# A change to a kernel

A Trainium2 kernel in raw Bass. Each change is traced through the code before it is run; then its result is given, and at the end why.

## The inputs

From the reference program:

~~~python
kernel_name = 'mk_gps_d1_gnn_r8_4bd44c'
~~~

The reference program's inputs, by name, type and shape:

~~~text
x: float32 [6250, 256]
src: int32 [206250]
dst: int32 [206250]
edge_type_16: int32 [206250]
L0_gnn_W_rel: float32 [16, 256, 256]
L0_gnn_W_self: float32 [256, 256]
L0_gnn_bias: float32 [256]
L0_mix_W_qkv: float32 [256, 768]
L0_mix_b_qkv: float32 [768]
L0_mix_W_out: float32 [256, 256]
L0_mix_b_out: float32 [256]
L0_ffn_sW1: float32 [256, 256]
L0_ffn_sb1: float32 [256]
L0_ffn_sW2: float32 [256, 128]
L0_ffn_sb2: float32 [128]
L0_ffn_sW3: float32 [128, 256]
L0_ffn_sb3: float32 [256]
L0_ffn_eW1: float32 [4, 256, 128]
L0_ffn_eb1: float32 [4, 128]
L0_ffn_eW2: float32 [4, 128, 64]
L0_ffn_eb2: float32 [4, 64]
L0_ffn_eW3: float32 [4, 64, 256]
L0_ffn_eb3: float32 [4, 256]
L0_ffn_gW: float32 [256, 4]
L0_ffn_gb: float32 [4]
~~~

## The kernel

This version passes the check below. Parts that the changes do not touch are left out, as marked.

~~~python
from contextlib import ExitStack
from math import ceil, floor, sqrt
import numpy as np
import concourse.bass as bass
from concourse import mybir
from concourse.alu_op_type import AluOpType as ALU
F32 = mybir.dt.float32
F16 = mybir.dt.float16
I32 = mybir.dt.int32
ACT = mybir.ActivationFunctionType
AX = mybir.AxisListType
P = 128
D = 256
H = D // P
R = 16
N = 6250
E = 206250
# ... lines 18 to 35 stand in the diff
CH = 7
NEB = -(-E // P)
RH = R // 4
REL_LOADS = H * R // RH
MS = 3
L1 = 1 + -(-(T - 1) // MS)
PS = 3
J2 = (T - L1) // 2
# ... lines 44 to 75 stand in the diff
    ctx = ExitStack()
    with ctx:
        def sb(name, shape, dt=F32):
            return ctx.enter_context(nc.sbuf_tensor(name, shape, dt))
        def sem(name):
            return ctx.enter_context(nc.semaphore(name))
# ... lines 82 to 90 left out
        ident = sb("ident", [P, P])
        iota16 = sb("iota16", [P, PAIRS], F16)
        group_c = sb("group_c", [P, 2 * BLOCKS + 1])
# ... lines 94 to 119 left out
        idx_t = sb("idx_t", [P, NG + GT, BLOCKS], I32)
        key_t = sb("key_t", [P, NG + GT, BLOCKS])
        hot_v = sb("hot_v", [P, BLOCKS])
# ... lines 123 to 125 left out
        hot = sb("hot", [P, OH, WMAX], F16)
# ... lines 127 to 132 left out
        (xn_m, xnt_m, k2, k2n, k4, q2, q4, q2n, q2nt, k2n_sum, k4_sum) = (work[:, j, :] for j in range(11))
# ... lines 134 to 140 left out
        gate = sb("gate", [P, 96])
# ... lines 142 to 148 left out
        tabc = (chunk(ring[:, :, :].rearrange("p a b -> p (a b)")[:, 4 * CH * D:6 * CH * D], 2 * D),
                chunk(work[:, 12:12 + CH, :].rearrange("p a b -> p (a b)").bitcast(F16), 2 * D))
# ... lines 151 to 165 stand in the diff
        wq_s = work[:, 6:12, :].rearrange("p (h c) d -> p h (c d)", h=H)
        bv_col = sb("bv_col", [P, H])
# ... lines 168 to 182 left out
        banks = [ctx.enter_context(nc.psum_tensor(f"bank{i}", [P, 512], F32)) for i in range(8)]
        GB = banks[4]
# ... lines 185 to 191 stand in the diff
            m_qtc m_q_out m_qt m_q2 m_q4 m_nb m_q2n m_sum m_in m_turned m_xnt m_xnt_out m_k m_k2 m_k2n m_k4
            m_used m_xn m_xh w16_ready w16_hi w16_lo mix_dve mix_act mix_pe p_in p_sd p_mix p_x1 p_ln p_xn2 p_xt
# ... lines 194 to 197 left out
        got = [sem(f"got{i}") for i in range(TB // RB)]
# ... lines 199 to 204 stand in the diff
        @block.sync
        def _(sp):
            sp.dma_start(rows, dst.rearrange("(r c) -> r c", c=ROW)).then_inc(s["rows_in"], 16)
            def ln_in(n, buf):
                c = 2 * n + buf
                own = xc[buf]
# ... lines 211 to 367 left out
        def _(pool):
            pool.memset(ones[:, :], 1.0).then_inc(s["idx_ready"], 1)
            pool.memset(zeros[:, :], 0.0).then_inc(s["idx_ready"], 1)
            pool.memset(hot_v[:, :], 1.0).then_inc(s["idx_ready"], 1)
            pool.memset(idx_t[:, NG:NG + GT, :], 0)
# ... lines 373 to 378 stand in the diff
                pool.tensor_tensor(tabc[buf][:, :, D:2 * D], xnc[buf], tabc[buf][:, :, 0:D], ALU.subtract)\
                    .then_inc(s["lo_ready"], 1)
# ... lines 381 to 387 stand in the diff
            pool.wait_ge(s["edges_pad"], 96)
# ... lines 389 to 396 stand in the diff
                ln_pool(k, 1)
            ln_pool(NC_P // 2, 0)
            pool.wait_ge(s["turned_s"], 5)
            for buf in range(2):
                pool.wait_ge(tab_out[buf], CHUNKS[buf] * 16)
            def indices(t, parity):
                pool.tensor_copy(idx_now[:, parity, :],
                                 idx_t[:, bass.ds(GT * t, GT), :].rearrange("p g b -> p (g b)"))\
                    .then_inc(s["idx_ready"], 1)
# ... lines 406 to 412 stand in the diff
                        indices(t + 1, 1 - parity)
                    if b % RB == 0 and (not isinstance(t, int) or t):
                        pool.wait_ge(s["blocks_used"], (t - 1) * TB + b + RB)
                        pool.sem_inc(s["batches"], 1)
                    pool.indirect_dma_start(ring[:, b, :], None, own,
                                            bass.IndirectOffsetOnAxis(ap=idx_now[:, parity, b:b + 1], axis=0),
                                            oob_is_err=False)\
                        .then_inc(got[b // RB], 16)
# ... lines 421 to 428 left out
            with pool.If(general > 0):
# ... lines 430 to 452 left out
                with pool.Fori(0, NG * PAIRS // P) as k:
                    pool.dma_start(gp_was, sums_d[bass.ds(k * P, P), :]).then_inc(s["gp_row_in"], 16)
                    pool.wait_ge(s["gp_row_made"], k + 1)
                    pool.sem_inc(s["batches"], 1)
                    pool.dma_start(sums_t[bass.ds(k * (2 * P), 2 * P), :].rearrange("(p a) d -> p a d", a=2),
# ... lines 458 to 471 stand in the diff
            with pool.If(general < 1):
                gather_all(table)
        @block.scalar
        def _(act):
# ... lines 476 to 504 left out
            act.wait_ge(s["edges_got"], 48)
            act.activation(srcf_g, src_g, ACT.Copy).then_inc(s["srcf_ready"], 1)
            ln_act(2, 0)
# ... lines 508 to 517 stand in the diff
                h, r0 = k * RH // R, k * RH % R
                act.wait_ge(rel_in[k % 2], (k // 2 + 1) * 16)
                act.activation(wr[:, 0, h, r0:r0 + RH, :], wstage[k % 2], ACT.Copy, scale=SCALE)\
# ... lines 521 to 534 stand in the diff
                if step == "xt":
# ... lines 536 to 538 left out
                    act.activation(xnt_m[:, 0:D], B7[:, 0:D], ACT.Copy, scale=1.0 / SCALE).then_inc(s["m_xh"], 1)
                elif step == "sq":
# ... lines 541 to 543 left out
                    act.activation(q2, B5[:, D:2 * D], ACT.Square, accum_out=stat[:, 3:4]).then_inc(s["m_q2"], 1)
                    act.activation(k2, B5[:, 0:D], ACT.Square, accum_out=stat[:, 0:1]).then_inc(s["m_k2"], 1)
                    act.wait_ge(s["m_q2"], m + 1)
                    act.activation(q4, q2, ACT.Square, accum_out=stat[:, 4:5]).then_inc(s["m_q4"], 1)
                    act.wait_ge(s["m_q4"], m + 1)
                    act.activation(stat[:, 5:6], stat[:, 4:5], ACT.Sqrt).then_inc(s["m_nb"], 1)
                elif step == "k4":
                    act.wait_ge(s["m_k2n"], m + 1)
                    act.activation(k4, k2n, ACT.Square).then_inc(s["m_k4"], 1)
                else:
                    act.wait_ge(s["m_qt"], m + 1)
# ... lines 555 to 561 stand in the diff
                act.activation(parts[:, 0, :, :], own[:, :, :], ACT.Copy, scale=SCALE)\
                    .then_inc(s["w16_hi"], 1)
                act.activation(parts[:, 2, :, :], own[:, :, :], ACT.Copy).then_inc(s["w16_hi"], 1)
            def g_and_m(t, ms, weights=False):
# ... lines 566 to 577 stand in the diff
            g_and_m(L1 - 1, (T - 3, T - 2, T - 1))
            act.wait_ge(s["mix_dve"], 3)
            act.activation(pcol[:, 4:6], pcol[:, 0:2], ACT.Sqrt).then_inc(s["mix_act"], 1)
            def p_act(p, step):
# ... lines 582 to 598 left out
                elif step == "exp":
                    act.wait_ge(s["p_max"], p + 1)
                    act.activation(gate[:, 4:8], gate[:, 0:4], ACT.Exp, bias=stat[:, 8:9],
                                   accum_out=stat[:, 9:10]).then_inc(s["p_exp"], 1)
# ... lines 603 to 612 left out
            STEPS = ["sd", "xt", "exp", "h1s", "exp2", "h1e", "h2"]
# ... lines 614 to 626 stand in the diff
                g_and_p(2 * j + L1, 0, PS * j)
                g_and_p(2 * j + (L1 + 1), 1, PS * j)
# ... lines 629 to 631 left out
        def _(dve):
            chain = {"n": 0}
            def link(ins):
                chain["n"] += 1
                ins.then_inc(s["dve_c"], 1)
                dve.wait_ge(s["dve_c"], chain["n"])
            def ln_dve(n, buf):
                c = 2 * n + buf
                last = isinstance(n, int) and c == NC_P - 1
                dve.wait_ge(x_in[buf], (n + 1 + last) * 16)
                K = 2 * CH + 1
                base = c * K
# ... lines 644 to 649 left out
                dve.wait_ge(s["dve_p"], base + 2 * CH)
# ... lines 651 to 653 left out
                dve.wait_ge(s["dve_p"], base + 2 * CH + 1)
                if not isinstance(n, int) or n:
                    dve.wait_ge(s["lo_ready"], c - 1)
                for j in range(CH):
# ... lines 658 to 698 stand in the diff
            ln_dve(2, 1)
# ... lines 700 to 702 left out
            link(dve.tensor_tensor(nxt_f, nxt, rows, ALU.subtract))
            link(dve.tensor_reduce(ec[0:ROWS, 0:1], nxt_f, AX.X, ALU.min))
            dve.tensor_scalar(bad[0:ROWS, 0:1], ec[0:ROWS, 0:1], 0.0, None, ALU.is_lt).then_inc(s["bad_ready"], 1)
            dve.wait_ge(s["flag_sum"], 1)
            link(dve.tensor_reduce(flag_f[:, :], banks[2][0:1, 0:4], AX.X, ALU.add))
# ... lines 708 to 717 stand in the diff
            dve.wait_ge(s["prep_dve"], 2)
            dve.wait_ge(s["lo_ready"], NC_P)
            def weights_dve(step):
                if step < REL_LOADS:
                    h, r0 = step * RH // R, step * RH % R
                    dve.wait_ge(s["prep_act"], 2 * step + 2)
                    dve.scalar_tensor_tensor(wr[:, 1, h, r0:r0 + RH, :].rearrange("p r d -> p (r d)"),
                                             wstage[step % 2].rearrange("p r d -> p (r d)"), SCALE,
                                             wr[:, 0, h, r0:r0 + RH, :].rearrange("p r d -> p (r d)"),
                                             ALU.mult, ALU.subtract).then_inc(s["rel_lo"], 1)
# ... lines 728 to 759 left out
                else:
                    k = step - (REL_LOADS + H + 3)
                    own, parts = ((wkq, wkq16), (wown, wown16))[k]
                    dve.wait_ge(s["w16_hi"], 2 * k + 2)
                    dve.scalar_tensor_tensor(parts[:, 1, :, :].rearrange("p h c -> p (h c)"),
                                             own[:, :, :].rearrange("p h c -> p (h c)"), SCALE,
                                             parts[:, 0, :, :].rearrange("p h c -> p (h c)"),
                                             ALU.mult, ALU.subtract).then_inc(s["w16_lo"], 1)
            def keys(t, b0, b1, n):
                for g in range(b0 // BLOCKS, (b1 - 1) // BLOCKS + 1):
                    lo, hi = max(b0, g * BLOCKS), min(b1, (g + 1) * BLOCKS)
                    own = key_t[:, bass.ds(GT * t + g, 1), lo - g * BLOCKS:hi - g * BLOCKS]
                    ins = dve.tensor_copy(key_now[:, lo:hi], own.rearrange("p o b -> p (o b)"))
                ins.then_inc(s["keys_ready"], 1)
                dve.wait_ge(s["keys_ready"], n)
            def one_hot(t, b):
                lo, hi = WIN[b % BLOCKS]
                w = (hi - lo) * R
                if b >= OH or not isinstance(t, int) or t:
                    dve.wait_ge(s["blocks_used"], t * TB + b - OH + 1)
                dve.tensor_scalar(hot[:, b % OH, 0:w], iota16[:, lo * R:hi * R], key_now[:, b:b + 1],
                                  hot_v[:, b % BLOCKS:b % BLOCKS + 1], ALU.is_equal, ALU.mult)\
                    .then_inc(s["hot_ready"], 1)
            def next_hot(t, b):
                if b == 0:
                    keys(t, AHEAD, TB, 2 * t + 2)
                if b == TB - AHEAD:
                    keys(t + 1, 0, AHEAD, 2 * t + 3)
                if b < TB - AHEAD:
# ... lines 789 to 801 stand in the diff
                if not isinstance(t, int) or t:
                    dve.wait_ge(s["u_out"], t * 16)
                dve.scalar_tensor_tensor(u_g[:, :], GB[:, D:2 * D], 0.0, x_g[:, :], ALU.max, ALU.add)\
                    .then_inc(s["u_half"], 1)
                dve.wait_ge(s["u_half"], t + 1)
                dve.tensor_tensor(u_g[:, :], u_g[:, :], GB[:, 0:D], ALU.add).then_inc(s["u_ready"], 1)
            NM = 6
            def m_dve(m, step, k=0, mask=False):
# ... lines 810 to 840 left out
                else:
# ... lines 842 to 845 left out
                    dve.tensor_tensor(k4_sum, k4_sum, k4, ALU.add).then_inc(s["m_sum"], 1)
            M_AT = {1: "xt", 2: "xn", 4: "k", 9: "sum"}
            WEIGHTS_AT = [0, 1, 2, 3, 4, 5, 6, 7, 8, 9, 11, 12, 14, 15, 16]
            def g_and_m(t, ms, u_late=True, weights=False):
                for b in range(TB):
                    next_hot(t, b)
                    if b == U_AT and u_late:
# ... lines 853 to 859 stand in the diff
                        elif not isinstance(m, int) or m < T - 1:
# ... lines 861 to 871 stand in the diff
                with dve.Fori(0, NEB) as k:
# ... lines 873 to 947 left out
            def p_dve(p, step):
# ... lines 949 to 1000 left out
                elif step == "h2g":
                    dve.wait_ge(s["p_h2"], 3 * p + 3)
                    dve.wait_ge(s["p_wb"], p + 1)
                    dve.tensor_tensor(h2g, h2, B7[:, 0:D], ALU.mult).then_inc(s["p_h2g"], 1)
                elif step == "out":
# ... lines 1006 to 1008 left out
                    dve.tensor_tensor(o_p, x1, B5[:, 0:D], ALU.add).then_inc(s["p_out"], 1)
            STEPS = ["x1", "xn2", "max", "gate", "gate2", "wt", "h2g", "out"]
            def g_and_p(t, half, p0, at=DVE_AT, u_late=True):
                for b in range(TB):
                    slot = half * TB + b
# ... lines 1014 to 1027 stand in the diff
                g_and_p(2 * j + L1, 0, PS * j)
                g_and_p(2 * j + (L1 + 1), 1, PS * j)
# ... lines 1030 to 1032 left out
            assert pchain["n"] == NPC
        @block.tensor
        def _(pe):
# ... lines 1036 to 1048 stand in the diff
                turn(k, srcf_g, banks[k])
            pe.wait_ge(s["edges_kf"], 1)
            for k in range(5):
                if 5 + k >= 8:
                    pe.wait_ge(s["turned_s"], 5 + k - 8 + 1)
# ... lines 1054 to 1056 left out
            pe.wait_ge(s["turned_s"], 5)
            mm(banks[2][0:1, 0:4], ones[:, 0:1], bad[:, :], start=True, stop=True).then_inc(s["flag_sum"], 1)
            pe.wait_ge(s["flag_ready"], 1)
            pe.wait_ge(s["turned_k"], 5)
            def weights_pe(step):
                if step == 0:
                    pe.wait_ge(s["mixing_in"], 3 * 16)
                    for hc in range(H):
                        for hr in range(H):
                            last = nc.tensor.transpose(B5[:, hc * D + hr * P:hc * D + (hr + 1) * P],
# ... lines 1067 to 1069 left out
                elif step == 1:
# ... lines 1071 to 1075 left out
                    for k in range(H):
                        last = mm(B7[:, 0:D], bvb[:, k, :], wo_s[:, k, :], start=(k == 0), stop=(k == H - 1))
                    last.then_inc(s["mixw_pe"], 1)
                else:
                    pe.wait_ge(s["mix_dve"], 1)
                    mm(B6[:, :], zeros[:, 0:P], zeros[:, :], start=True, stop=True).then_inc(s["mixw_pe"], 1)
                    pe.wait_ge(s["bias_parts"], 3 * 16)
                    pe.wait_ge(s["rel_lo"], REL_LOADS)
# ... lines 1084 to 1110 stand in the diff
                if not isinstance(t, int) or t:
                    pe.wait_ge(s["u_ready"], t)
                mm(GB[:, :], ones16[:, :], bias16[:, 2 * D:4 * D], start=True, stop=False)
                for h in range(H):
# ... lines 1115 to 1125 stand in the diff
                last.then_inc(s["w_done"], 1)
            def m_pe(m, step, k):
                later = not isinstance(m, int) or m > 0
                if step == "xt":
# ... lines 1130 to 1132 left out
                    for h in range(H):
                        last = nc.tensor.transpose(B7[:, h * P:(h + 1) * P], xn_m[k][:, h * P:(h + 1) * P], ident[:, :])
                    last.then_inc(s["m_turned"], 1)
                elif step == "kq":
# ... lines 1137 to 1140 left out
                    for h in range(H):
                        for w, part in ((0, 0), (1, 0), (2, 1)):
                            last = mm(B5[:, :], xnt_m[:, part * D + h * P:part * D + (h + 1) * P],
                                      wkq16[:, w, h, :], start=False, stop=(h == H - 1 and w == 2))
                    last.then_inc(s["m_k"], 1)
                elif step == "sum":
                    pe.wait_ge(s["m_k2n"], m + 1)
                    for h in range(H):
                        last = mm(B6[:, h * D:(h + 1) * D], xn_m[k][:, h * P:(h + 1) * P], k2n, start=False, stop=True,
                                  skip_group_check=True)
                    last.then_inc(s["m_used"], 1)
                else:
                    pe.wait_ge(s["m_q2n"], m + 1)
                    for h in range(H):
# ... lines 1155 to 1161 stand in the diff
                    if before and b == 0:
# ... lines 1163 to 1169 stand in the diff
                with pe.Fori(0, NEB) as k:
                    pe.wait_ge(s["gp_key"], k + 1)
                    mm(banks[0][:, 0:P], gp_keys, ident[:, :], start=True, stop=True).then_inc(s["gp_wide"], 1)
# ... lines 1173 to 1198 left out
            def p_pe(p, step):
# ... lines 1200 to 1236 left out
                elif step == "l2":
# ... lines 1238 to 1245 left out
                    for e in range(EX):
                        o = (e % 2) * EH2
                        last = mm(B6[o:o + EH2, (1 + e // 2) * P:(2 + e // 2) * P], ew2[:, e, :], h1[:, H + e, :],
                                  start=True, stop=True)
                    last.then_inc(s["p_l2"], 1)
                elif step == "l3":
# ... lines 1252 to 1254 left out
                    for j in range(H):
                        last = mm(B5[:, 0:D], h2g[:, j * P:(j + 1) * P], ew3[:, j, :], start=False, stop=(j == H - 1))
                    last.then_inc(s["p_l3"], 1)
            STEPS = ["mix", "xt", "l1", "wt", "l2", "l3"]
            def g_and_p(t, half, p0, at=PE_AT, before=True):
# ... lines 1260 to 1266 stand in the diff
                        relations(t - 1)
            g_and_p(L1, 0, 0, PE_AT_0, before=False)
            g_and_p(L1 + 1, 1, 0, PE_AT_0)
            with pe.Fori(1, J2) as j:
                g_and_p(2 * j + L1, 0, PS * j)
# ... lines 1272 to 1280 left out
def consts():
    ident = np.eye(P, dtype=np.float32)
    iota = np.tile(np.arange(PAIRS, dtype=np.float16), (P, 1))
# ... lines 1284 to 1297 left out
def kernel(**inputs):
# ... lines 1299 to 1302 left out
    for name, a in [(n, inputs[n]) for n in _INS] + list(consts().items()):
        a = np.ascontiguousarray(a)
        arrays[name] = a
        args.append(nc.dram_tensor(name, a.shape, mybir.dt.from_np(a.dtype), kind="ExternalInput").ap())
    args.append(nc.dram_tensor("out", (N, D), F32, kind="ExternalOutput").ap())
# ... lines 1308 to 1310 left out
~~~

## The check

Each version is built for the chip and then run in the instruction-level simulator with its race detector on. The run must end, and the outputs must be finite and agree with the reference within bounds. A version can fail by a data race, a semaphore race, a deadlock, NaN or inf, wrong values, a read of memory that it has not written, or a refusal by the build. The simulator fills memory that was never written with NaN and refuses most reads of bytes that still belong to an earlier tile.

## Change 1, to the kernel above

~~~diff
--- before.py
+++ after.py
@@ -18,18 +18,24 @@
 T = -(-N // P)
 TAIL = N - (T - 1) * P
 NP = T * P
-GN = 64
+GN = 128
 GT = P // GN
 NG = T * GT
 PAIRS = GN * R
 DEG = E / N
-BLOCKS = 18
+FWD, BWD = 18, 17
+BLOCKS = FWD + BWD
 CAP = BLOCKS * P
+HALF = FWD * P
+HALVES = 2 * T
+MASKED = HALF - 5 * P
+FAR = 2.0 ** 20
 TB = GT * BLOCKS
 BANK_N = 32
 ROWS, ROW = 125, E // 125
 EPAD = E + CAP
 PADDST = 8191
+PAD_EDGES = ceil((NP - N) * DEG)
 SCALE = 64.0
 EPS_LN, EPS_DIV, EPS_NORM = 1e-5, 1e-7, 1e-12
 Z = 4.3
@@ -44,32 +50,43 @@
 EX, EH1, EH2 = 4, 128, 64
 BIAS = 4 * D + EX
 POST_C = 16 + P * H + 1 + P
-RB = 6
+RB = 5
 OH = 12
 U_AT = 3
 AHEAD = 8
 MSLOT = TB // MS
 PSLOT = 2 * TB // PS
-PE_AT = ((0, 1, 3, 10, 12, 17), (0, 9, 10, 16, 18, 22), (0, 9, 10, 16, 18, 22))
+PE_AT = ((0, 1, 3, 10, 12, 17), (0, 9, 10, 16, 18, 21), (0, 9, 10, 16, 18, 21))
 ACT_AT = ((1, 2, 5, 5, 7, 8, 13), (2, 9, 11, 12, 13, 14, 19), (2, 9, 11, 12, 13, 14, 19))
-DVE_AT = ((0, 2, 4, 6, 8, 10, 14, 18), (1, 4, 10, 11, 14, 16, 20, 23), (1, 4, 10, 11, 14, 16, 20, 23))
-PE_AT_0 = ((5, 11, 13, 18, 20, 23),) + PE_AT[1:]
+DVE_AT = ((0, 2, 4, 6, 8, 10, 14, 18), (1, 4, 10, 11, 14, 16, 20, 22), (1, 4, 10, 11, 14, 16, 20, 22))
+PE_AT_0 = ((5, 11, 13, 18, 20, 22),) + PE_AT[1:]
 ACT_AT_0 = ((7, 11, 13, 13, 14, 15, 21),) + ACT_AT[1:]
-DVE_AT_0 = ((6, 9, 13, 13, 15, 18, 22, 23),) + DVE_AT[1:]
+DVE_AT_0 = ((6, 9, 13, 13, 15, 18, 21, 22),) + DVE_AT[1:]
+def reach(b):
+    lo = floor(P * b / DEG - Z * sqrt((DEG - 1) * P * b / DEG) / DEG)
+    hi = ceil(P * (b + 1) / DEG + Z * sqrt((DEG - 1) * P * (b + 1) / DEG) / DEG) + 1
+    return max(lo, 0), min(hi, GN)
+GP_FWD, GP_BWD = 0, FWD + 1
+GP_HALF = GN // 8
 def windows():
-    out = []
-    for b in range(BLOCKS):
-        lo = floor(P * b / DEG - Z * sqrt((DEG - 1) * P * b / DEG) / DEG)
-        hi = ceil(P * (b + 1) / DEG + Z * sqrt((DEG - 1) * P * (b + 1) / DEG) / DEG) + 1
-        if b < 2 * (GN // 8):
-            lo, hi = min(lo, 8 * (b // 2)), max(hi, 8 * (b // 2) + 8)
-        out.append((max(lo, 0), min(hi, GN)))
+    out = [reach(b) for b in range(FWD)]
+    for b in range(BWD):
+        lo, hi = reach(BWD - 1 - b)
+        out.append((GN - hi, GN - lo))
+    for first, base in ((GP_FWD, 0), (GP_BWD, GN // 2)):
+        for b in range(GP_HALF):
+            n, (lo, hi) = base + 8 * (b // 2), out[first + b]
+            out[first + b] = (min(lo, n), max(hi, n + 8))
     return out
 WIN = windows()
 W16_ACT_AT = (12, 14)
 WMAX = max(hi - lo for lo, hi in WIN) * R
-LAST0 = max(b for b, (lo, hi) in enumerate(WIN) if lo < BANK_N)
-FIRST1 = min(b for b, (lo, hi) in enumerate(WIN) if hi > BANK_N)
+QUARTERS = GN // BANK_N
+IN_QUARTER = [[b for b, (lo, hi) in enumerate(WIN) if lo < (q + 1) * BANK_N and hi > q * BANK_N]
+              for q in range(QUARTERS)]
+FIRST = [bs[0] for bs in IN_QUARTER]
+LAST = [bs[-1] for bs in IN_QUARTER]
+assert FIRST[2] > LAST[0] + 1 and FIRST[3] > LAST[1] + 1 and FIRST[0] == 0 and LAST[3] == TB - 1
 def build(nc, x, src, dst, etype, w_rel, w_self, g_bias, w_qkv, b_qkv, w_out, b_out, s_w1, s_b1,
           s_w2, s_b2, s_w3, s_b3, e_w1, e_b1, e_w2, e_b2, e_w3, e_b3, g_w, g_b,
           c_ident, c_iota, c_group, c_post, c_pad, out):
@@ -151,15 +168,18 @@
         rows = ring_f[0:ROWS, 3 * CH * D:3 * CH * D + ROW].bitcast(I32)
         nxt = ring_f[0:ROWS, 3 * CH * D + ROW:3 * CH * D + 2 * ROW].bitcast(I32)
         wr_f = wr[:, :, :, :, :].rearrange("p a b c d -> p (a b c d)").bitcast(F32)
-        src_g, dst_g, typ_g = (wr_f[0:NG, j * CAP:(j + 1) * CAP].bitcast(I32) for j in range(3))
-        key_g, srcf_g = (wr_f[0:NG, j * CAP:(j + 1) * CAP] for j in (3, 4))
+        src_g, dst_g, typ_g = (wr_f[0:HALVES, j * HALF:(j + 1) * HALF].bitcast(I32) for j in range(3))
+        key_g, srcf_g = (wr_f[0:HALVES, j * HALF:(j + 1) * HALF] for j in (3, 4))
+        places = wr_f[:, 5 * HALF:5 * HALF + HALF - MASKED]
         wstage = (work[:, 12:12 + RH, :], work[:, 12 + RH:12 + 2 * RH, :])
         st = sb("st", [P, CH, 6])
         mv = sb("mv", [P, CH, 2])
         rstd = sb("rstd", [P, CH])
         ec = sb("ec", [P, 8])
         ei = sb("ei", [P, 2], I32)
-        rfb = sb("rfb", [ROWS, NG])
+        rfb = sb("rfb", [ROWS, HALVES])
+        half_c = sb("half_c", [P, 8])
+        win = sb("win", [P, 4, FWD])
         bad = sb("bad", [P, 4])
         wvt_s = work[:, 2:4, :]
         wo_s = work[:, 4:6, :]
@@ -185,7 +205,7 @@
         B5, B6, B7 = banks[5:8]
         names = """search_in consts_in x_in0 x_in1 weights_in mixing_in bias_in rel_in0 rel_in1 pad_made edges_pad
             rows_in next_in ln_done sd_ready xn_ready hi_ready lo_ready tab_out0 tab_out1 rf_ready rf_wide
-            row_ready row_got start_ready edges_got edges_kf srcf_ready turned turned_k turned_s prep_dve
+            row_ready row_got start_ready spans_ready places_made edges_got edges_kf srcf_ready turned turned_k turned_s prep_dve
             prep_act rel_lo mixw_pe idx_ready keys_ready hot_ready blocks_used hi_done lo_done w_done xg_in
             u_half u_ready u_out bias_parts batches bad_ready flag_sum flag_ready gp_clear gp_in0 gp_in1 gp_in2
             gp_key gp_wide gp_made gp_got gp_sum gp_new gp_out gp_row_in gp_row_made gp_row_out gp_done dve_g
@@ -199,6 +219,8 @@
         block = ctx.enter_context(nc.Block())
         def chunk_rows(c):
             return slice(c * CH * P, (c + 1) * CH * P)
+        def turned_part(k):
+            return [(o, (4 * k, min(4, n - 4 * k))) for o, n in enumerate((FWD, BWD))]
         NC_P = T // CH
         CHUNKS = (NC_P - NC_P // 2, NC_P // 2)
         assert NC_P == 7
@@ -373,6 +395,8 @@
             pool.memset(bad[:, :], 0.0).then_inc(s["idx_ready"], 1)
             pool.memset(gate[:, :], 1.0).then_inc(s["idx_ready"], 1)
             pool.memset(eps_ln[:, :], EPS_LN).then_inc(s["idx_ready"], 1)
+            pool.iota(places, [[1, HALF - MASKED]], base=MASKED, channel_multiplier=0,
+                      allow_small_or_imprecise_dtypes=True).then_inc(s["places_made"], 1)
             def ln_pool(n, buf):
                 c = 2 * n + buf
                 pool.wait_ge(s["hi_ready"], c + 1)
@@ -381,7 +405,7 @@
             pool.wait_ge(s["row_ready"], 1)
             pool.indirect_dma_start(key_g[:, 0:ROW].bitcast(I32), None,
                                     dst.rearrange("(r c) -> r c", c=ROW),
-                                    bass.IndirectOffsetOnAxis(ap=ei[0:NG, 0:1], axis=0),
+                                    bass.IndirectOffsetOnAxis(ap=ei[0:HALVES, 0:1], axis=0),
                                     bounds_check=ROWS - 1, oob_is_err=False).then_inc(s["row_got"], 16)
             ln_pool(0, 0)
             ln_pool(0, 1)
@@ -389,8 +413,8 @@
             pool.wait_ge(s["start_ready"], 1)
             for full, own in ((dst_p, dst_g), (src_p, src_g), (typ_p, typ_g)):
                 pool.indirect_dma_start(own, None,
-                                        full[0:(EPAD // CAP) * CAP].rearrange("(r c) -> r c", c=CAP),
-                                        bass.IndirectOffsetOnAxis(ap=ei[0:NG, 1:2], axis=1),
+                                        full[0:(EPAD // HALF) * HALF].rearrange("(r c) -> r c", c=HALF),
+                                        bass.IndirectOffsetOnAxis(ap=ei[0:HALVES, 1:2], axis=1),
                                         bounds_check=E, oob_is_err=False).then_inc(s["edges_got"], 16)
             with pool.Fori(1, NC_P // 2) as k:
                 ln_pool(k, 0)
@@ -406,7 +430,7 @@
             def gather(t, parity, own):
                 pool.wait_ge(s["idx_ready"], t + 7)
                 for b in range(TB):
-                    if b == BLOCKS:
+                    if b == FWD:
                         if not isinstance(t, int) or t:
                             for r in range(TB // RB):
                                 pool.wait_ge(got[r], t * (RB * 16))
@@ -458,14 +482,17 @@
                                    gp_parts).then_inc(s["gp_row_out"], 16)
                     pool.wait_ge(s["gp_row_out"], k * 16 + 16)
                     pool.sem_inc(s["batches"], 1)
-                blocks8 = idx_t[:, 0:NG, 0:2 * (GN // 8)].rearrange("p g (c a) -> p g c a", a=2)
-                pool.iota(blocks8, [[2 * PAIRS, NG], [2 * P, GN // 8], [1, 2]], base=0, channel_multiplier=2)
-                pool.iota(key_t[:, 0:NG, 0:2 * (GN // 8)].rearrange("p g (c a) -> p g c a", a=2),
-                          [[0, NG], [P, GN // 8], [0, 2]], base=0, channel_multiplier=1,
-                          allow_small_or_imprecise_dtypes=True)
-                pool.memset(idx_t[:, 0:NG, 2 * (GN // 8):BLOCKS], 0)
-                pool.memset(key_t[:, 0:NG, 2 * (GN // 8):BLOCKS], -1.0)
-                pool.memset(hot_v[:, 0:2 * (GN // 8):2], SCALE)
+                for first, base in ((GP_FWD, 0), (GP_BWD, GN // 2)):
+                    own = slice(first, first + GP_HALF)
+                    pool.iota(idx_t[:, 0:NG, own].rearrange("p g (c a) -> p g c a", a=2),
+                              [[2 * PAIRS, NG], [2 * P, GP_HALF // 2], [1, 2]], base=2 * R * base,
+                              channel_multiplier=2)
+                    pool.iota(key_t[:, 0:NG, own].rearrange("p g (c a) -> p g c a", a=2),
+                              [[0, NG], [P, GP_HALF // 2], [0, 2]], base=R * base, channel_multiplier=1,
+                              allow_small_or_imprecise_dtypes=True)
+                    pool.memset(hot_v[:, first:first + GP_HALF:2], SCALE)
+                pool.memset(idx_t[:, 0:NG, GP_FWD + GP_HALF:GP_BWD], 0)
+                pool.memset(key_t[:, 0:NG, GP_FWD + GP_HALF:GP_BWD], -1.0)
                 pool.drain().then_inc(s["gp_done"], 1)
                 pool.wait_ge(s["gp_done"], 1)
                 gather_all(sums_t)
@@ -508,10 +535,11 @@
             ln_act(2, 1)
             for k in range(5):
                 act.wait_ge(s["turned"], k + 1)
-                b0, nb = 4 * k, min(4, BLOCKS - 4 * k)
-                act.activation(idx_t[:, 0:NG, b0:b0 + nb].rearrange("p g b -> p b g"),
-                               banks[k][:, 0:nb * P].rearrange("p (b c) -> p b c", c=P)[:, :, 0:NG], ACT.Copy)\
-                    .then_inc(s["turned_s"], 1)
+                for o, (b0, nb) in turned_part(k):
+                    last = act.activation(idx_t[:, 0:NG, o * FWD + b0:o * FWD + b0 + nb].rearrange("p g b -> p b g"),
+                                          banks[k][:, 0:nb * P].rearrange("p (b c) -> p b c", c=P)
+                                          [:, :, o * T:(o + 1) * T], ACT.Copy)
+                last.then_inc(s["turned_s"], 1)
             ln_act(NC_P // 2, 0)
             act.wait_ge(s["turned_k"], 5)
             for k in range(REL_LOADS):
@@ -521,14 +549,14 @@
                     .then_inc(s["prep_act"], 1)
                 act.activation(wr[:, 2, h, r0:r0 + RH, :], wstage[k % 2], ACT.Copy)\
                     .then_inc(s["prep_act"], 1)
-            def hi_part(t, g, q):
-                n0 = g * GN + q * BANK_N
-                act.wait_ge(s["blocks_used"], t * TB + g * BLOCKS + (LAST0, BLOCKS - 1)[q] + 1)
-                if g + q == 0 and (not isinstance(t, int) or t):
+            def hi_part(t, q):
+                n0 = q * BANK_N
+                act.wait_ge(s["blocks_used"], t * TB + LAST[q] + 1)
+                if q == 0 and (not isinstance(t, int) or t):
                     act.wait_ge(s["w_done"], t)
                 for h in range(H):
                     act.activation(s_hi[:, h, :, n0:n0 + BANK_N],
-                                   banks[2 * q + h][:, :].rearrange("p (n r) -> p r n", r=R),
+                                   banks[2 * (q % 2) + h][:, :].rearrange("p (n r) -> p r n", r=R),
                                    ACT.Copy, scale=1.0 / SCALE).then_inc(s["hi_done"], 1)
             def m_act(m, step):
                 later = not isinstance(m, int) or m > 0
@@ -555,7 +583,7 @@
                     if later:
                         act.wait_ge(s["m_q_out"], m * 16)
                     act.activation(q2nt, B7[:, D:2 * D], ACT.Copy).then_inc(s["m_qtc"], 1)
-            M_AT = {1: "xt", 3: "sq", 7: "k4", 11: "qt"}
+            M_AT = {1: "xt", 3: "sq", 7: "k4", 10: "qt"}
             def w16_act(k):
                 own, parts = ((wkq, wkq16), (wown, wown16))[k]
                 act.wait_ge(s["w16_ready"], k + 1)
@@ -566,12 +594,10 @@
                 for b in range(TB):
                     if weights and b in W16_ACT_AT:
                         w16_act(W16_ACT_AT.index(b))
-                    if b % MSLOT in M_AT and ms[b // MSLOT] is not None:
+                    if b < MS * MSLOT and b % MSLOT in M_AT and ms[b // MSLOT] is not None:
                         m_act(ms[b // MSLOT], M_AT[b % MSLOT])
-                    if b % BLOCKS == LAST0:
-                        hi_part(t, b // BLOCKS, 0)
-                    if b % BLOCKS == BLOCKS - 1:
-                        hi_part(t, b // BLOCKS, 1)
+                    if b in LAST:
+                        hi_part(t, LAST.index(b))
             g_and_m(0, (None, None, 0), weights=True)
             with act.Fori(1, L1 - 1) as t:
                 g_and_m(t, (MS * t - 2, MS * t - 1, MS * t))
@@ -614,13 +640,11 @@
             def g_and_p(t, half, p0, at=ACT_AT):
                 for b in range(TB):
                     slot = half * TB + b
-                    for k, a in enumerate(at[slot // PSLOT]):
+                    for k, a in enumerate(at[slot // PSLOT] if slot < PS * PSLOT else ()):
                         if slot % PSLOT == a:
                             p_act(p0 + slot // PSLOT, STEPS[k])
-                    if b % BLOCKS == LAST0:
-                        hi_part(t, b // BLOCKS, 0)
-                    if b % BLOCKS == BLOCKS - 1:
-                        hi_part(t, b // BLOCKS, 1)
+                    if b in LAST:
+                        hi_part(t, LAST.index(b))
             g_and_p(L1, 0, 0, ACT_AT_0)
             g_and_p(L1 + 1, 1, 0, ACT_AT_0)
             with act.Fori(1, J2) as j:
@@ -658,41 +682,67 @@
                     ins = dve.tensor_scalar(xnc[buf][:, j, :], xc[buf][:, j, :], mv[:, j, 0:1], rstd[:, j:j + 1],
                                             ALU.subtract, ALU.mult)
                 ins.then_inc(s["xn_ready"], 1)
-            first_node = group_c[0:NG, 2 * BLOCKS:2 * BLOCKS + 1]
+            hv = slice(0, HALVES)
+            first_col = group_c[hv, 2 * BLOCKS:2 * BLOCKS + 1]
+            is_bwd, anchor, base_node, shift, span = (half_c[hv, j:j + 1] for j in range(5))
             dve.wait_ge(s["rows_in"], 16)
-            dve.tensor_copy(rfb[:, :], rows[:, 0:1].to_broadcast([ROWS, NG])).then_inc(s["rf_ready"], 1)
+            dve.tensor_copy(rfb[:, :], rows[:, 0:1].to_broadcast([ROWS, HALVES])).then_inc(s["rf_ready"], 1)
             ln_dve(0, 0)
             dve.wait_ge(s["search_in"], 32)
             dve.wait_ge(s["idx_ready"], 6)
+            link(dve.tensor_scalar(is_bwd, first_col, float(T * GN), None, ALU.is_ge))
+            link(dve.scalar_tensor_tensor(anchor, is_bwd, float(-(T - 1) * GN), first_col, ALU.mult, ALU.add))
+            link(dve.scalar_tensor_tensor(base_node, is_bwd, float(-T * GN), first_col, ALU.mult, ALU.add))
+            link(dve.tensor_scalar(shift, ident[hv, HALVES - 1:HALVES], float(PAD_EDGES), None, ALU.mult))
+            link(dve.scalar_tensor_tensor(shift, is_bwd, float(-BWD * P), shift, ALU.mult, ALU.add))
             dve.wait_ge(s["rf_wide"], 1)
-            link(dve.tensor_scalar(rfb[0:NG, 0:NG], banks[0][0:NG, 0:NG], first_node, None, ALU.is_lt, ALU.add,
-                                   accum_out=ec[0:NG, 1:2]))
-            link(dve.tensor_scalar(rfb[0:NG, 0:ROWS - NG], banks[0][0:NG, NG:ROWS], first_node, None, ALU.is_lt,
-                                   ALU.add, accum_out=ec[0:NG, 2:3]))
-            link(dve.tensor_tensor(ec[0:NG, 3:4], ec[0:NG, 1:2], ec[0:NG, 2:3], ALU.add))
-            link(dve.tensor_scalar(ec[0:NG, 4:5], ec[0:NG, 3:4], -1.0, 0.0, ALU.add, ALU.max))
-            dve.tensor_copy(ei[0:NG, 0:1], ec[0:NG, 4:5]).then_inc(s["row_ready"], 1)
+            link(dve.tensor_scalar(rfb[hv, hv], banks[0][hv, hv], anchor, None, ALU.is_lt, ALU.add,
+                                   accum_out=ec[hv, 1:2]))
+            link(dve.tensor_scalar(rfb[hv, 0:ROWS - HALVES], banks[0][hv, HALVES:ROWS], anchor, None, ALU.is_lt,
+                                   ALU.add, accum_out=ec[hv, 2:3]))
+            link(dve.tensor_tensor(ec[hv, 3:4], ec[hv, 1:2], ec[hv, 2:3], ALU.add))
+            link(dve.tensor_scalar(ec[hv, 4:5], ec[hv, 3:4], -1.0, 0.0, ALU.add, ALU.max))
+            dve.tensor_copy(ei[hv, 0:1], ec[hv, 4:5]).then_inc(s["row_ready"], 1)
             ln_dve(0, 1)
             dve.wait_ge(s["row_got"], 16)
             row_f = srcf_g[:, 0:ROW]
             link(dve.tensor_copy(row_f, key_g[:, 0:ROW].bitcast(I32)))
-            link(dve.tensor_scalar(key_g[:, 0:ROW], row_f, first_node, None, ALU.is_lt, ALU.add,
-                                   accum_out=ec[0:NG, 5:6]))
-            dve.scalar_tensor_tensor(ei[0:NG, 1:2], ec[0:NG, 4:5], float(ROW), ec[0:NG, 5:6], ALU.mult, ALU.add)\
+            link(dve.tensor_scalar(key_g[:, 0:ROW], row_f, anchor, None, ALU.is_lt, ALU.add,
+                                   accum_out=ec[hv, 5:6]))
+            link(dve.scalar_tensor_tensor(ec[hv, 6:7], ec[hv, 4:5], float(ROW), ec[hv, 5:6], ALU.mult, ALU.add))
+            dve.tensor_scalar(ei[hv, 1:2], ec[hv, 6:7], shift, 0.0, ALU.add, ALU.max)\
                 .then_inc(s["start_ready"], 1)
             ln_dve(1, 0)
             ln_dve(1, 1)
+            fwd_lo, fwd_hi = group_c[hv, 0:FWD], group_c[hv, BLOCKS:BLOCKS + FWD]
+            bwd_lo, bwd_hi = group_c[hv, FWD:BLOCKS], group_c[hv, BLOCKS + FWD:2 * BLOCKS]
+            for j, (fwd, bwd, none) in enumerate(((fwd_lo, bwd_lo, -FAR), (fwd_hi, bwd_hi, FAR))):
+                link(dve.tensor_tensor(win[hv, 2 + j, 0:BWD], bwd, fwd[:, 0:BWD], ALU.subtract))
+                link(dve.scalar_tensor_tensor(win[hv, j, 0:BWD], win[hv, 2 + j, 0:BWD], is_bwd, fwd[:, 0:BWD],
+                                              ALU.mult, ALU.add))
+                link(dve.scalar_tensor_tensor(win[hv, j, BWD:FWD], is_bwd, none, fwd[:, BWD:FWD], ALU.mult, ALU.add))
+            link(dve.memset(half_c[hv, 4:5], FAR))
+            dve.wait_ge(s["spans_ready"], 1)
+            link(dve.tensor_tensor(half_c[0:T, 5:7], banks[7][0:T, 0:2], ec[0:T, 4:6], ALU.subtract))
+            link(dve.scalar_tensor_tensor(half_c[0:T, 7:8], half_c[0:T, 5:6], float(ROW), half_c[0:T, 6:7], ALU.mult,
+                                          ALU.add))
+            link(dve.tensor_scalar(half_c[0:T, 7:8], half_c[0:T, 7:8], float(-BWD * P), None, ALU.add))
+            link(dve.scalar_tensor_tensor(half_c[0:T, 4:5], ident[0:T, T - 1:T], float(PAD_EDGES), half_c[0:T, 7:8],
+                                          ALU.mult, ALU.add))
+            link(dve.tensor_scalar(bad[0:T, 2:3], half_c[0:T, 4:5], float(MASKED), None, ALU.is_lt))
+            link(dve.tensor_scalar(bad[0:T, 3:4], half_c[0:T, 4:5], float(HALF), None, ALU.is_gt))
+            dve.wait_ge(s["places_made"], 1)
+            link(dve.tensor_scalar(places[hv, :], places[hv, :], span, FAR, ALU.is_ge, ALU.mult))
             dve.wait_ge(s["edges_got"], 48)
             rel = dst_g.bitcast(F32)
-            link(dve.tensor_scalar(rel, dst_g, first_node, None, ALU.subtract))
-            dve.scalar_tensor_tensor(key_g, rel, float(R), typ_g, ALU.mult, ALU.add).then_inc(s["edges_kf"], 1)
+            link(dve.tensor_scalar(rel, dst_g, base_node, None, ALU.subtract))
+            link(dve.scalar_tensor_tensor(key_g, rel, float(R), typ_g, ALU.mult, ALU.add))
+            dve.tensor_tensor(key_g[:, MASKED:HALF], key_g[:, MASKED:HALF], places[hv, :], ALU.add)\
+                .then_inc(s["edges_kf"], 1)
             in_block = rel.rearrange("p (b c) -> p b c", c=P)
-            link(dve.tensor_tensor(gate[0:NG, 0:BLOCKS], in_block[:, :, P - 1], group_c[0:NG, BLOCKS:2 * BLOCKS],
-                                   ALU.is_ge))
-            link(dve.tensor_tensor(gate[0:NG, BLOCKS:2 * BLOCKS], in_block[:, :, 0], group_c[0:NG, 0:BLOCKS],
-                                   ALU.is_lt))
-            link(dve.tensor_reduce(bad[0:NG, 1:2], gate[0:NG, 0:2 * BLOCKS], AX.X, ALU.add))
-            link(dve.tensor_scalar(bad[0:NG, 2:3], rel[:, CAP - 1:CAP], float(GN), None, ALU.is_lt))
+            link(dve.tensor_tensor(gate[hv, 0:FWD], in_block[:, :, P - 1], win[hv, 1, :], ALU.is_ge))
+            link(dve.tensor_tensor(gate[hv, FWD:2 * FWD], in_block[:, :, 0], win[hv, 0, :], ALU.is_lt))
+            link(dve.tensor_reduce(bad[hv, 1:2], gate[hv, 0:2 * FWD], AX.X, ALU.add))
             ln_dve(2, 0)
             dve.wait_ge(s["xn_ready"], NC_P - 2)
             dve.memset(xc[0][96:P, CH - 1, :], 0.0).then_inc(s["pad_made"], 1)
@@ -708,10 +758,11 @@
             dve.tensor_copy(flag[:, :], flag_f[:, :]).then_inc(s["flag_ready"], 1)
             for k in range(5):
                 dve.wait_ge(s["turned"], 5 + k + 1)
-                b0, nb = 4 * k, min(4, BLOCKS - 4 * k)
-                dve.tensor_copy(key_t[:, 0:NG, b0:b0 + nb].rearrange("p g b -> p b g"),
-                                banks[(5 + k) % 8][:, 0:nb * P].rearrange("p (b c) -> p b c", c=P)[:, :, 0:NG])\
-                    .then_inc(s["turned_k"], 1)
+                for o, (b0, nb) in turned_part(k):
+                    last = dve.tensor_copy(key_t[:, 0:NG, o * FWD + b0:o * FWD + b0 + nb].rearrange("p g b -> p b g"),
+                                           banks[(5 + k) % 8][:, 0:nb * P].rearrange("p (b c) -> p b c", c=P)
+                                           [:, :, o * T:(o + 1) * T])
+                last.then_inc(s["turned_k"], 1)
             dve.wait_ge(s["turned_k"], 5)
             dve.memset(gate[:, :], 1.0).then_inc(s["prep_dve"], 1)
             dve.memset(key_t[:, NG:NG + GT, :], -1.0).then_inc(s["prep_dve"], 1)
@@ -789,13 +840,13 @@
                     one_hot(t, b + AHEAD)
                 else:
                     one_hot(t + 1, b + AHEAD - TB)
-            def lo_part(t, g, q):
-                n0 = g * GN + q * BANK_N
+            def lo_part(t, q):
+                n0 = q * BANK_N
                 for h in range(H):
-                    dve.wait_ge(s["hi_done"], (4 * t + 2 * g + q) * H + h + 1)
+                    dve.wait_ge(s["hi_done"], (QUARTERS * t + q) * H + h + 1)
                     dve.scalar_tensor_tensor(
                         s_lo[:, h, :, n0:n0 + BANK_N], s_hi[:, h, :, n0:n0 + BANK_N], -SCALE,
-                        banks[2 * q + h][:, :].rearrange("p (n r) -> p r n", r=R), ALU.mult, ALU.add)\
+                        banks[2 * (q % 2) + h][:, :].rearrange("p (n r) -> p r n", r=R), ALU.mult, ALU.add)\
                         .then_inc(s["lo_done"], 1)
             def u_part(t):
                 dve.wait_ge(s["w_done"], t + 1)
@@ -853,7 +904,7 @@
                         u_part(t - 1)
                     if weights and b in WEIGHTS_AT:
                         weights_dve(WEIGHTS_AT.index(b))
-                    if b % MSLOT in M_AT and ms[b // MSLOT] is not None:
+                    if b < MS * MSLOT and b % MSLOT in M_AT and ms[b // MSLOT] is not None:
                         m = ms[b // MSLOT]
                         if M_AT[b % MSLOT] != "xn":
                             m_dve(m, M_AT[b % MSLOT], mask=isinstance(m, int) and m == T - 1)
@@ -861,11 +912,9 @@
                             m_dve(m + 1, "xn", (b // MSLOT + 1) % MS)
                     if weights and b == (MS - 1) * MSLOT - 1:
                         m_dve(0, "xn", MS - 1)
-                    if b % BLOCKS == LAST0 + 1:
-                        lo_part(t, b // BLOCKS, 0)
-                    if b == BLOCKS:
-                        lo_part(t, 0, 1)
-                lo_part(t, 1, 1)
+                    if b - 1 in LAST:
+                        lo_part(t, LAST.index(b - 1))
+                lo_part(t, QUARTERS - 1)
             dve.wait_ge(s["consts_in"], 32)
             general = dve.value_load(flag[0:1, 0:1])
             with dve.If(general > 0):
@@ -1014,14 +1063,12 @@
                     next_hot(t, b)
                     if b == U_AT and u_late:
                         u_part(t - 1)
-                    for k, a in enumerate(at[slot // PSLOT]):
+                    for k, a in enumerate(at[slot // PSLOT] if slot < PS * PSLOT else ()):
                         if slot % PSLOT == a:
                             p_dve(p0 + slot // PSLOT, STEPS[k])
-                    if b % BLOCKS == LAST0 + 1:
-                        lo_part(t, b // BLOCKS, 0)
-                    if b == BLOCKS:
-                        lo_part(t, 0, 1)
-                lo_part(t, 1, 1)
+                    if b - 1 in LAST:
+                        lo_part(t, LAST.index(b - 1))
+                lo_part(t, QUARTERS - 1)
             g_and_p(L1, 0, 0, DVE_AT_0, u_late=False)
             g_and_p(L1 + 1, 1, 0, DVE_AT_0)
             with dve.Fori(1, J2) as j:
@@ -1036,13 +1083,16 @@
             mm = nc.tensor.matmul
             pe.wait_ge(s["search_in"], 32)
             pe.wait_ge(s["rf_ready"], 1)
-            mm(banks[0][0:NG, 0:ROWS], rfb[:, 0:NG], ident[0:ROWS, 0:ROWS], start=True, stop=True)\
+            mm(banks[0][0:HALVES, 0:ROWS], rfb[:, 0:HALVES], ident[0:ROWS, 0:ROWS], start=True, stop=True)\
                 .then_inc(s["rf_wide"], 1)
+            pe.wait_ge(s["start_ready"], 1)
+            mm(banks[7][0:T, 0:2], ident[0:HALVES, T:HALVES], ec[0:HALVES, 4:6], start=True, stop=True)\
+                .then_inc(s["spans_ready"], 1)
             def turn(k, source, bank):
-                for j in range(min(4, BLOCKS - 4 * k)):
+                for j in range(min(4, FWD - 4 * k)):
                     b = 4 * k + j
-                    last = nc.tensor.transpose(bank[:, j * P:j * P + NG], source[:, b * P:(b + 1) * P],
-                                               ident[0:NG, 0:NG])
+                    last = nc.tensor.transpose(bank[:, j * P:j * P + HALVES], source[:, b * P:(b + 1) * P],
+                                               ident[0:HALVES, 0:HALVES])
                 last.then_inc(s["turned"], 1)
             pe.wait_ge(s["srcf_ready"], 1)
             for k in range(5):
@@ -1084,27 +1134,24 @@
                     pe.wait_ge(s["weights_in"], 8 * 16)
                     pe.wait_ge(s["w16_lo"], 2)
             def agg(t, b):
-                g, bb = b // BLOCKS, b % BLOCKS
-                lo, hi = WIN[bb]
+                lo, hi = WIN[b]
                 if b % RB == 0:
                     pe.wait_ge(got[b // RB], (t + 1) * RB * 16)
-                n_before = 4 * t + 2 * g
-                if bb == 0 and (b or not isinstance(t, int) or t):
-                    pe.wait_ge(s["lo_done"], (n_before - 1) * H)
-                if bb == FIRST1 and (b >= BLOCKS or not isinstance(t, int) or t):
-                    pe.wait_ge(s["lo_done"], n_before * H)
+                if b in FIRST:
+                    q = FIRST.index(b)
+                    if q >= 2 or not isinstance(t, int) or t:
+                        pe.wait_ge(s["lo_done"], (QUARTERS * t + q - 1) * H)
                 pe.wait_ge(s["hot_ready"], t * TB + b + 1)
-                for q in range(2):
+                for q in range(QUARTERS):
                     l, r = max(lo, q * BANK_N), min(hi, (q + 1) * BANK_N)
                     if l >= r:
                         continue
-                    first = 0 if q == 0 else FIRST1
                     for h in range(H):
                         for part in range(2):
-                            last = mm(banks[2 * q + h][:, (l - q * BANK_N) * R:(r - q * BANK_N) * R],
+                            last = mm(banks[2 * (q % 2) + h][:, (l - q * BANK_N) * R:(r - q * BANK_N) * R],
                                       ring[:, b, part * D + h * P:part * D + (h + 1) * P],
                                       hot[:, b % OH, (l - lo) * R:(r - lo) * R],
-                                      start=(bb == first and part == 0), stop=True, skip_group_check=True)
+                                      start=(b == FIRST[q] and part == 0), stop=True, skip_group_check=True)
                 last.then_inc(s["blocks_used"], 1)
             def relations(t):
                 pe.wait_ge(s["xg_in"], (t + 1) * 32)
@@ -1115,11 +1162,11 @@
                     for w, part in ((0, 0), (1, 0), (2, 1)):
                         mm(GB[:, :], xnt_g[:, part, h, :], wown16[:, w, h, :], start=False, stop=False)
                 for h in range(H):
-                    pe.wait_ge(s["hi_done"], (4 * t + 3) * H + h + 1)
+                    pe.wait_ge(s["hi_done"], (QUARTERS * t + 3) * H + h + 1)
                     for r in range(R):
                         for w in (0, 1):
                             mm(GB[:, D:2 * D], s_hi[:, h, r, :], wr[:, w, h, r, :], start=False, stop=False)
-                    pe.wait_ge(s["lo_done"], (4 * t + 3) * H + h + 1)
+                    pe.wait_ge(s["lo_done"], (QUARTERS * t + 3) * H + h + 1)
                     for r in range(R):
                         last = mm(GB[:, D:2 * D], s_lo[:, h, r, :], wr[:, 2, h, r, :], start=False,
                                   stop=(h == H - 1 and r == R - 1))
@@ -1155,7 +1202,7 @@
                         last = nc.tensor.transpose(B7[:, D + h * P:D + (h + 1) * P], q2n[:, h * P:(h + 1) * P],
                                                    ident[:, :])
                     last.then_inc(s["m_qt"], 1)
-            M_AT = {0: "xt", 2: "kq", 8: "sum", 11: "qt"}
+            M_AT = {0: "xt", 2: "kq", 8: "sum", 10: "qt"}
             def g_and_m(t, ms, before=True, weights=False):
                 for b in range(TB):
                     agg(t, b)
@@ -1163,7 +1210,7 @@
                         relations(t - 1)
                     if weights and b == 18:
                         weights_pe(2)
-                    if b % MSLOT in M_AT and ms[b // MSLOT] is not None:
+                    if b < MS * MSLOT and b % MSLOT in M_AT and ms[b // MSLOT] is not None:
                         m_pe(ms[b // MSLOT], M_AT[b % MSLOT], b // MSLOT)
             general = pe.value_load(flag[0:1, 0:1])
             with pe.If(general > 0):
@@ -1260,7 +1307,7 @@
                 for b in range(TB):
                     slot = half * TB + b
                     agg(t, b)
-                    for k, a in enumerate(at[slot // PSLOT]):
+                    for k, a in enumerate(at[slot // PSLOT] if slot < PS * PSLOT else ()):
                         if slot % PSLOT == a:
                             p_pe(p0 + slot // PSLOT, STEPS[k])
                     if before and b == 0:
~~~

### Trace

**1. Hunks in order.**
- Constants: `GN` 64→128, so GT=1, NG=49, PAIRS=2048. FWD/BWD=18/17, so BLOCKS=TB=35 (was TB=36), HALF=2304, HALVES=98, MASKED=1664. `RB` 6→5. `OH = 12` and `AHEAD = 8` stay. MSLOT=11, PSLOT=23; step tables shift.
- `windows()`, `FIRST`, `LAST`: four quarters on banks 0-3.
- Buffers: `places` in `wr_f`; `half_c`, `win`; `rfb` by HALVES.
- Semaphores `spans_ready`, `places_made`; helper `turned_part`.
- Pool: `places` iota, gathers of HALF, `b == FWD`, general-path iotas.
- ACT: split turned copies, `hi_part(t, q)`, guards on slots.
- DVE: search, spans, masking, `lo_part(t, q)`, guards.
- PE: spans matmul on `banks[7]`, `turn`, `agg`, `relations`, tables.

**2. Do the new setup regions fit?** `wr[:, part, h, r, :]` with three parts in F16 gives 3·2·16·256·2 = 49152 bytes, or 12288 floats. `places` ends at 5·2304+640 = 12160, inside. If the ring has TB slots of 512 F16, `ring_f` has 8960 floats, and `nxt` ends at 5376+3300 = 8676, inside. `iota16` grows by 2 KiB and `hot` by about 768 bytes. The total cannot be formed, because the other allocations are left out.

**3. Are the search and mask right?** For p=49+t, `anchor` is (t+1)·128 and `base_node` is t·128. The backward start is the next group's start minus 2176; row 97 adds PAD_EDGES=726. The spans matmul picks `ec[49+t, 4:6]` through `ident[0:HALVES, T:HALVES]`. Forward places at or past the span gain 2^20 and match no key; backward rows have span FAR and gain 0. `bad` flags spans outside 1664..2304. `pe.wait_ge(s["start_ready"], 1)` follows the writes of `ec`. `banks[7]` is reused by the third key turn, which waits on `edges_kf`, after the DVE read. The contents of the pad constants are left out.

**4. Who writes `places` first?** `pool.iota(places, ...)` with `places_made`; DVE waits on it before its in-place compare. The ACT weight copies into `wr` follow `turned_k`. Closed. The new `DVE` operands take at most one PSUM tensor.

**5. Do quarters that share banks collide?** By hand, FIRST=[0, 7, 14, 25] and LAST=[9, 20, 27, 34]. Quarter 2 reuses banks 0 and 1 at block 14; `agg` waits for lo_done ≥ (4t+1)·2, which means quarters 0 and 1-before-it are counted up to quarter 0 of this tile. Quarter 3 at block 25 waits (4t+2)·2, covering quarter 1. Quarter 0 of tile t waits (4t−1)·2, covering quarter 2 of t−1. Each `start` falls on the first block of a quarter, so the bits of the bank are cleared once; the PSUM page of the Trainium skill says the clear covers the whole bank in the written quadrants. These waits hold.

**6. Can these waits form a cycle?** DVE runs `lo_part(t, 0)` at b=10, after making hot 18. ACT's `hi_part` waits for block 9. PE needs this only at block 14. Quarter 1: DVE at b=21, PE at 25. Quarter 2: DVE at b=28, needed in the next tile at block 0, whose hot was made at b=27. The M steps at 0/1/3/10 and the P steps with last places 21 and 22 keep producer before consumer. No cycle appears.

**7. Gather with b=18 inside batch 3 (blocks 15-19).** At b=18 three DMAs of tile t on `got[3]` are issued. They were issued only after `blocks_used` ≥ (t−1)·35+20, so PE had already seen got[3] ≥ t·80. The wait for t·80 is met by the older DMAs alone. `idx_now[1-parity]` is therefore free. Closed.

**8. Does the hot ring still rotate correctly across tiles?** The slot is `hot[:, b % OH, 0:w]` on DVE and `hot[:, b % OH, ...]` on PE, with b the block within the tile. With TB=36, 36 mod 12 = 0, so slot numbers carried on smoothly. With TB=35, 35 mod 12 = 11. Block 34 uses slot 10, and block 0 of the next tile uses slot 0, not slot 11.

The wait is `dve.wait_ge(s["blocks_used"], t * TB + b - OH + 1)`. It permits reuse once the block 12 earlier in global order is used. For tile t+1, b=0 it waits for 35t+24, meaning blocks 0..23 of tile t. The last reader of slot 0 is block 24 (24 mod 12 = 0), which needs 35t+25. For b=1 the wait is 35t+25, while slot 1 is read by block 25, needing 35t+26. For b=0..10 the wait is one short; b=11 is right (slot 11 was last read by block 23).

**9. Does anything else order those pairs?** Tile 0, `g_and_m(0, (None, None, 0), weights=True)`: M steps run in slot 2, blocks 22-32. `one_hot(1, 0)` comes at DVE b=27. At b=26 the "k" step depends on ACT's "sq", which depends on PE's "kq", issued after `agg(0, 24)`; that may cover slot 0 by luck.

`one_hot(1, 1)` comes first in DVE's b=28, through `next_hot(t, b)`, before `lo_part(t, 2)`. Its own wait is 25. The preceding DVE steps reach PE only as far as b=24: "k" at 26 depends on kq at 24, and `lo_part(t, 1)` on block 20. Block 25's matmuls read slot 1. PE's work at 25 has no other printed signal to DVE by then. So the write of `hot[:, 1]` and the reads by block 25 are unordered.

`one_hot(1, 4)` is a second case: DVE b=31 waits 28, while slot 4 is read by block 28 (count 29). `lo_part(t, 2)` covers block 27 only, and "sum" at b=31 comes after `next_hot`. The P phases repeat the pattern.

**10. Would the read-after side be wrong too?** PE waits `hot_ready` ≥ t·TB+b+1, which orders block 25 after its own hot but not before the overwrite. If DVE wins, block 25 multiplies by another tile's one-hot, giving wrong sums. The direct fault is the unordered write.

**11. Remaining places.** `turned_part` gives (4k, 4) for both halves and at k=4 two and one columns; the bank columns read stop at 98, all written. `relations` waits (4t+3)·H+h+1, correct for quarter 3. The general path covers columns 0-15, 16-18 and 19-34 of the tables. No fault found there.

**12. Weighing.** A refusal over space cannot be excluded but nothing printed points to it. The hot ring fault lies in tile 0 already and depends on no data. No printed wait orders block 25's matmul reads against the write of `one_hot(1, 1)`. The forecast is that the race detector stops the run on `hot`, before any wrong values are compared.

Verdict before the run: it fails with a data race (chance of passing: 4 in 100).

### Result

The version failed with a data race.

~~~text
RaceCondition: Single-core race (core 0)
WRITE(hot) without proper synchronization with prior op READ(hot) which is PE instruction #203, but this WRITE is only synchronized with PE instructions through #199.
Prior Instruction I-4789 :  PE Matmult out=[dt.float32@bank1_set+304:[[512, 128], [1, 208]]] in=[dt.float16@hot_set+288:[[3456, 128], [1, 208]], dt.float16@ring_set+13184:[[17920, 128], [1, 128]]] start_tensor_calc=False stop_tensor_calc=True tile_size=(128, 128) tile_position=(0, 0) 
Current Instruction I-2596 : DVE TensorScalarPtr wait:S[blocks_used]>=25 out=[dt.float16@hot_set+288:[[3456, 128], [1, 176]]] in=[dt.float16@iota16_set:[[2048, 128], [1, 176]], dt.float32@key_now_set+1:[[35, 128], [1, 1]], dt.float32@hot_v_set+1:[[35, 128], [1, 1]]] op0=AluOpType.is_equal reverse0=False op1=AluOpType.mult reverse1=False apply_transpose=False is_tensor_scalar_addr=False is_scalar_tensor_tensor=False is_tensor_tensor_scan=False negate_second_output=False  update:S[hot_ready]++1
Prior Instruction Traceback:
  File 
~~~

## Trying a fix

Step 8 found this fault and step 9 its first unordered pair. I-2596 is `one_hot(1, 1)`: `hot_set+288` is slot 1 and its wait is 25. PE's I-4789, instruction #203, is block 25 reading that slot, while the wait reaches only #199. The wait must count the slot's last reader across the tile boundary; slots and space can stay.

~~~diff
--- before.py
+++ after.py
@@ -828,5 +828,6 @@
                 w = (hi - lo) * R
                 if b >= OH or not isinstance(t, int) or t:
-                    dve.wait_ge(s["blocks_used"], t * TB + b - OH + 1)
+                    reader = b - OH if b >= OH else b + (TB - 1 - b) // OH * OH - TB
+                    dve.wait_ge(s["blocks_used"], t * TB + (reader + 1))
                 dve.tensor_scalar(hot[:, b % OH, 0:w], iota16[:, lo * R:hi * R], key_now[:, b:b + 1],
                                   hot_v[:, b % BLOCKS:b % BLOCKS + 1], ALU.is_equal, ALU.mult)\
~~~

For blocks 0 to 10 of a later tile the wait becomes t·35+b-10, which counts blocks 24 to 34 of the tile before; block 11 needs only block 23, and later blocks keep their wait. DVE at b=27 now needs block 24, whose hot was made at b=16, so no cycle appears. The printed PE steps need no DVE step that comes later. The risk left is a second fault in the setup or in left-out lines that this race hid. Chance of passing: 85 in 100.

The patched version passed the check.

The run confirms that the new wait clears the race and that no fault hidden behind it fails the check; the patched version was not run on a chip. It cures the fault with exact counts, keeps `OH` and the 35 blocks, and makes DVE wait for one more block of PE before it writes blocks 0 to 10 of a later tile. "the wait reaches only #199" is inexact: the message calls the WRITE synchronized through #199, while count 25 ends at block 24.

## Why change 1 failed

A wait that frees a ring slot must count the slot's last reader. The rule follows from the code: `hot[:, b % OH, 0:w]` restarts at slot 0 in each tile. With TB at 36, a multiple of 12, the block 12 earlier in global order was that reader. The Trainium skill's architecture page says engines run in parallel and synchronize only through semaphores, so a chip could multiply block 25 by another tile's one-hot.

The trace in hindsight. Step 8 decided it, and step 9 named the very pair. The recount gives FIRST [0, 7, 14, 25], LAST [9, 20, 27, 34], block 1's width 176 and block 25's window 83 to 98, all agreeing with the trace or the message. For b=11 the old wait, 35t, was safe but counted 11 blocks more than the slot's reader needs; the patched version waits for 35t-11. Step 2's conditional ring size is settled by the printed stride 17920 = 35·512. Step 3 left the pad constants open, and step 2 the space total; the patched version passed with both unchanged. Step 9's second case, `one_hot(1, 4)` waiting 28 where 29 is needed, has the same cause, and the patch raises it to 29.

To carry over. When a change alters the number of blocks per tile and a ring slot is chosen by the block index within the tile, recompute the reuse wait at the tile boundary. A wait of "ring depth blocks ago" names the slot's last reader there only if the block count is a multiple of the depth.
